# Scratch storage for the normalised residual term in the attention tail of the perceiver kernel

A Trainium2 kernel in raw Bass, reviewed for correctness before it was run.

## The reference

~~~python
import numpy as np
import jax
import jax.numpy as jnp
def _softmax(x, axis=-1):
    return jax.nn.softmax(x, axis=axis)
def _gelu(x):
    return jax.nn.gelu(x, approximate=True)
def _silu(x):
    return jax.nn.silu(x)
def _sigmoid(x):
    return jax.nn.sigmoid(x)
def _layernorm(x, axis=-1, eps=1e-05):
    m = jnp.mean(x, axis=axis, keepdims=True)
    v = jnp.var(x, axis=axis, keepdims=True)
    return (x - m) / jnp.sqrt(v + eps)
def _scatter_add(tgt, idx, src, axis=0):
    return tgt.at[idx].add(src)
def _segment_sum(src, seg, n):
    return jax.ops.segment_sum(src, seg, n)
kernel_name = 'mk_perceiver_d1_seqx_r4_73dd31'
def setup_inputs(seed: int=0):
    np.random.seed(seed)
    _w = jnp.asarray
    def _rec_inputs():
        import jax
        import jax.numpy as jnp
        _rk = jax.random.key(seed)
        x = -0.000125 + 0.9999 * jax.random.normal(jax.random.fold_in(_rk, 1), (1, 128, 512), jnp.float32)
        _lenS = 128 - jax.random.randint(jax.random.fold_in(_rk, 7), (1,), 0, max(1, 128 // 4) + 1, jnp.int32)
        _lenS2 = 12544 - jax.random.randint(jax.random.fold_in(_rk, 8), (1,), 0, max(1, 12544 // 4) + 1, jnp.int32)
        _ctx_2048P = jax.random.normal(jax.random.fold_in(_rk, 11), (1, 16, 512), jnp.float32)
        _ctx_2048c = jax.random.dirichlet(jax.random.fold_in(_rk, 511), 0.3 * jnp.ones((16,), jnp.float32), (1, 12544))
        _ctx_2048t = jnp.einsum('bsk,bkd->bsd', _ctx_2048c, _ctx_2048P)
        _ctx_2048t = _ctx_2048t * jax.lax.rsqrt(jnp.mean(jnp.square(_ctx_2048t)) + 1e-12) * 0.953939
        ctx_2048 = -1.52775e-05 + 0.999936 * (_ctx_2048t + 0.3 * jax.random.normal(jax.random.fold_in(_rk, 611), (1, 12544, 512), jnp.float32))
        _validS = jnp.arange(128)[None, :] < _lenS[:, None]
        _validS2 = jnp.arange(12544)[None, :] < _lenS2[:, None]
        _causal = jnp.tril(jnp.ones((128, 128), dtype=bool))
        mask_BxS2_ff1 = jnp.where(jnp.ones((1, 12544), dtype=bool), 1.0, 0.0).astype(jnp.float32)
        return (x, ctx_2048, mask_BxS2_ff1)
    x, ctx_2048, mask_BxS2_ff1 = _rec_inputs()
    def _L0_xattn_setup():
        import jax, jax.numpy as jnp
        import numpy as np
        H = 512
        NH = 16
        HD = H // NH
        FD = 64
        key = jax.random.key(seed)
        ks = jax.random.split(key, 12)
        B, S = (4, 1024)
        s = 1.0 / np.sqrt(H)
        sf = 1.0 / np.sqrt(HD)
        return {'query': jax.random.normal(ks[0], (B, S, H), jnp.float32), 'key': jax.random.normal(ks[1], (B, S, H), jnp.float32), 'value': jax.random.normal(ks[2], (B, S, H), jnp.float32), 'attention_mask': jnp.ones((B, S), jnp.float32), 'Wq': jax.random.normal(ks[3], (H, H), jnp.float32) * s, 'bq': jnp.zeros((H,), jnp.float32), 'Wk': jax.random.normal(ks[4], (H, H), jnp.float32) * s, 'bk': jnp.zeros((H,), jnp.float32), 'Wv': jax.random.normal(ks[5], (H, H), jnp.float32) * s, 'bv': jnp.zeros((H,), jnp.float32), 'Wqf': jax.random.normal(ks[6], (FD, HD), jnp.float32) * sf, 'Wkf': jax.random.normal(ks[7], (FD, HD), jnp.float32) * sf, 'Wo': jax.random.normal(ks[8], (H, H), jnp.float32) * s, 'bo': jnp.zeros((H,), jnp.float32)}
    _L0_xattn_all = _L0_xattn_setup()
    _L0_xattn_in = {k: v for k, v in _L0_xattn_all.items() if k in ('Wq', 'bq', 'Wk', 'bk', 'Wv', 'bv', 'Wqf', 'Wkf', 'Wo', 'bo')}
    del _L0_xattn_all
    def _L0_attn_setup():
        import jax, jax.numpy as jnp
        import numpy as np
        EPS = 1.1920929e-07
        def _rms(x):
            return x * jax.lax.rsqrt(jnp.mean(x * x, axis=-1, keepdims=True) + EPS)
        key = jax.random.key(seed)
        k0, k1, k2, k3 = jax.random.split(key, 4)
        B, S, D, DFF = (4, 512, 512, 2048)
        x = jax.random.normal(k0, (B, S, D), dtype=jnp.float32)
        w_qkv = jax.random.normal(k1, (3 * D, D), dtype=jnp.float32) * 0.02
        w_swiglu = jax.random.normal(k2, (2 * DFF, D), dtype=jnp.float32) * 0.02
        w_out = jax.random.normal(k3, (D, DFF), dtype=jnp.float32) * 0.02
        return {'x': x, 'w_qkv': w_qkv, 'w_swiglu': w_swiglu, 'w_out': w_out}
    _L0_attn_all = _L0_attn_setup()
    _L0_attn_in = {k: v for k, v in _L0_attn_all.items() if k in ('w_qkv', 'w_swiglu', 'w_out')}
    del _L0_attn_all
    def _L0_ffn_setup():
        import jax, jax.numpy as jnp
        import numpy as np
        DIM = 512
        HIDDEN = 2048
        NUM_EXPERTS = 2
        BATCH, SEQ = (4, 256)
        key = jax.random.key(seed)
        k1, k2, k3, k4 = jax.random.split(key, 4)
        x = jax.random.normal(k1, (BATCH, SEQ, DIM), dtype=jnp.float32)
        w_router = jax.random.normal(k2, (NUM_EXPERTS, DIM), dtype=jnp.float32) * (1.0 / np.sqrt(DIM))
        w_fc = jax.random.normal(k3, (NUM_EXPERTS, HIDDEN, DIM), dtype=jnp.float32) * (1.0 / np.sqrt(DIM))
        w_proj = jax.random.normal(k4, (NUM_EXPERTS, DIM, HIDDEN), dtype=jnp.float32) * (1.0 / np.sqrt(HIDDEN))
        return {'x': x, 'w_router': w_router, 'w_fc': w_fc, 'w_proj': w_proj}
    _L0_ffn_all = _L0_ffn_setup()
    _L0_ffn_in = {k: v for k, v in _L0_ffn_all.items() if k in ('w_router', 'w_fc', 'w_proj')}
    del _L0_ffn_all
    return {'x': x, 'ctx_2048': ctx_2048, 'mask_BxS2_ff1': mask_BxS2_ff1, 'L0_xattn_Wq': _L0_xattn_in['Wq'], 'L0_xattn_bq': _L0_xattn_in['bq'], 'L0_xattn_Wk': _L0_xattn_in['Wk'], 'L0_xattn_bk': _L0_xattn_in['bk'], 'L0_xattn_Wv': _L0_xattn_in['Wv'], 'L0_xattn_bv': _L0_xattn_in['bv'], 'L0_xattn_Wqf': _L0_xattn_in['Wqf'], 'L0_xattn_Wkf': _L0_xattn_in['Wkf'], 'L0_xattn_Wo': _L0_xattn_in['Wo'], 'L0_xattn_bo': _L0_xattn_in['bo'], 'L0_attn_w_qkv': _L0_attn_in['w_qkv'], 'L0_attn_w_swiglu': _L0_attn_in['w_swiglu'], 'L0_attn_w_out': _L0_attn_in['w_out'], 'L0_ffn_w_router': _L0_ffn_in['w_router'], 'L0_ffn_w_fc': _L0_ffn_in['w_fc'], 'L0_ffn_w_proj': _L0_ffn_in['w_proj']}
def reference(x, ctx_2048, mask_BxS2_ff1, L0_xattn_Wq, L0_xattn_bq, L0_xattn_Wk, L0_xattn_bk, L0_xattn_Wv, L0_xattn_bv, L0_xattn_Wqf, L0_xattn_Wkf, L0_xattn_Wo, L0_xattn_bo, L0_attn_w_qkv, L0_attn_w_swiglu, L0_attn_w_out, L0_ffn_w_router, L0_ffn_w_fc, L0_ffn_w_proj):
    import jax
    import jax.numpy as jnp
    def _L0_xattn_ref(query, key, value, attention_mask, Wq, bq, Wk, bk, Wv, bv, Wqf, Wkf, Wo, bo):
        import jax, jax.numpy as jnp
        import numpy as np
        H = 512
        NH = 16
        HD = H // NH
        FD = 64
        B, Sq, _ = query.shape
        Sk = key.shape[1]
        def heads(x, W, b, S):
            return (x @ W.T + b).reshape(B, S, NH, HD).transpose(0, 2, 1, 3)
        q = heads(query, Wq, bq, Sq)
        k = heads(key, Wk, bk, Sk)
        v = heads(value, Wv, bv, Sk)
        q_prime = jax.nn.relu(jnp.einsum('bhnd,fd->bhnf', q, Wqf))
        k_prime = jax.nn.relu(jnp.einsum('bhnd,fd->bhnf', k, Wkf))
        k_prime = k_prime * attention_mask[:, None, :, None]
        kv = jnp.einsum('bhnf,bhne->bhfe', k_prime, v)
        qkv = jnp.einsum('bhmf,bhfe->bhme', q_prime, kv)
        k_sum = jnp.sum(k_prime, axis=2)
        qk_sum = jnp.einsum('bhmf,bhf->bhm', q_prime, k_sum)[..., None]
        out = qkv / (qk_sum + 1e-08)
        out = out.transpose(0, 2, 1, 3).reshape(B, Sq, H)
        return out @ Wo.T + bo
    def _L0_attn_ref(x, w_qkv, w_swiglu, w_out):
        import jax, jax.numpy as jnp
        import numpy as np
        EPS = 1.1920929e-07
        def _rms(x):
            return x * jax.lax.rsqrt(jnp.mean(x * x, axis=-1, keepdims=True) + EPS)
        qkv = _rms(x) @ w_qkv.T
        q, k, v = jnp.split(qkv, 3, axis=-1)
        q = _rms(q)
        k = _rms(k)
        w = jnp.exp(k)
        kv_cum = jnp.cumsum(w * v, axis=1)
        w_cum = jnp.cumsum(w, axis=1)
        y = jax.nn.sigmoid(q) * (kv_cum / (w_cum + 1e-06))
        uv = y @ w_swiglu.T
        u, g = jnp.split(uv, 2, axis=-1)
        return x + u * jax.nn.silu(g) @ w_out.T
    def _L0_ffn_ref(x, w_router, w_fc, w_proj):
        import jax, jax.numpy as jnp
        import numpy as np
        DIM = 512
        HIDDEN = 2048
        NUM_EXPERTS = 2
        BATCH, SEQ = (4, 256)
        bsz, seq, dim = x.shape
        num_experts = w_router.shape[0]
        x_flat = x.reshape(-1, dim)
        logits = x_flat @ w_router.T
        probs = jax.nn.softmax(logits, axis=-1)
        top_idx = jnp.argmax(probs, axis=-1)
        top_weight = jnp.take_along_axis(probs, top_idx[:, None], axis=1)[:, 0]
        h = jnp.einsum('nd,ehd->enh', x_flat, w_fc)
        a = jnp.square(jnp.where(h >= 0, h, 0.5 * h))
        expert_out = jnp.einsum('enh,edh->end', a, w_proj)
        mask = (top_idx[None, :] == jnp.arange(num_experts)[:, None]).astype(x.dtype)
        out = jnp.einsum('end,en->nd', expert_out, mask * top_weight[None, :])
        return out.reshape(bsz, seq, dim)
    x = x + _L0_xattn_ref(_layernorm(x, axis=-1), ctx_2048, ctx_2048, mask_BxS2_ff1, L0_xattn_Wq, L0_xattn_bq, L0_xattn_Wk, L0_xattn_bk, L0_xattn_Wv, L0_xattn_bv, L0_xattn_Wqf, L0_xattn_Wkf, L0_xattn_Wo, L0_xattn_bo)
    x = x + _L0_attn_ref(_layernorm(x, axis=-1), L0_attn_w_qkv, L0_attn_w_swiglu, L0_attn_w_out)
    x = x + _L0_ffn_ref(_layernorm(x, axis=-1), L0_ffn_w_router, L0_ffn_w_fc, L0_ffn_w_proj)
    return x
_drawn_inputs = setup_inputs
def setup_inputs(seed=0):
    import zlib
    import numpy as np
    out = dict(_drawn_inputs(seed))
    spreads = {'L0_xattn_bq': (0.0, 0.8),
     'L0_xattn_bk': (0.0, 0.8),
     'L0_xattn_bv': (0.0, 0.1),
     'L0_xattn_bo': (0.0, 0.1)}
    factors = {'L0_attn_w_qkv': 8.0,
     'L0_attn_w_swiglu': 8.0,
     'L0_attn_w_out': 8.0,
     'L0_ffn_w_router': 6.656,
     'L0_ffn_w_fc': 6.157,
     'L0_ffn_w_proj': 5.406}
    for name, (base, spread) in spreads.items():
        noise = np.random.default_rng([zlib.crc32(name.encode()), seed]).standard_normal(out[name].shape)
        drawn = base * np.exp(spread * noise) if base else spread * noise
        out[name] = jnp.asarray(drawn.astype(out[name].dtype))
    for name, factor in factors.items():
        out[name] = (out[name] * factor).astype(out[name].dtype)
    return out
~~~

## The kernel before

This version failed with a data race:

~~~text
RaceCondition: Single-core race (core 0)
WRITE(eq) without proper synchronization with prior op READ(eq) which is DVE instruction #1120, but this WRITE is only synchronized with DVE instructions through #1118.
Prior Instruction I-2023 : DVE TensorTensor wait:S[vector_chain]>=12 out=[dt.float32@x1_set:[[512, 128], [1, 512]]] in=[dt.float32@x1_set:[[512, 128], [1, 512]], dt.float32@eq_set:[[512, 128], [1, 512]]] op=AluOpType.add  update:S[vector_chain]++1
Current Instruction I-556 : ACT Activation wait:S[qkv_done]>=1 out=[dt.float32@eq_set:[[512, 128], [1, 512]], dt.float32@stat_set+10:[[32, 128], [1, 1]]] in=[dt.float32@v_bank_set:[[512, 128], [1, 512]], 0, 0.04419417382415922, 0] func=ActivationFunctionType.Square  update:S[squares_ready]++1
~~~

Parts that the change does not touch are left out, as marked.

~~~python
import concourse.bass as bass
from concourse import mybir
from contextlib import ExitStack
P = 128
D = 512
KC = D // P
NH = 16
HD = D // NH
FD = 64
NF = NH * FD
S_CTX = 12544
CHUNK = 256
TILES = CHUNK // P
NC = S_CTX // CHUNK
NT = S_CTX // P
GRP = P // HD
NG = NH // GRP
GF = GRP * FD
NPAIR = NF // P
PAIR = 2 * HD
JOBS = 4
DFF = 2048
LN_EPS = 1e-5
RMS_EPS = 1.1920929e-07
DEN_EPS = 1e-8
CUM_EPS = 1e-6
QKV_AT, SWI_AT = 0, KC * 3 * D
EARLY = SWI_AT + KC * 2 * DFF
PIECE = 1024
NPIECE = EARLY // PIECE
STAGE = EARLY - 8 * PIECE
def perceiver_kernel(nc, x_in, ctx_in, mask_in, wq_in, bq_in, wk_in, bk_in, wv_in, bv_in, bdq_in, bdk_in,
                     bo_in, wo_in, early_in, wout_in, wr_in, fc_in, proj_in, ident_in, tri_in, fold_in, out):
    f32, f32r = mybir.dt.float32, mybir.dt.float32r
    ALU, ACT, AX = mybir.AluOpType, mybir.ActivationFunctionType, mybir.AxisListType
    ctx = ExitStack()
    with ctx:
        def sb(name, shape, dt=f32, where=ctx):
            return where.enter_context(nc.sbuf_tensor(name, shape, dt))
        def sem(name):
            return ctx.enter_context(nc.semaphore(name))
        early = sb("early", [P, EARLY])
        x_sb = sb("x_sb", [P, D])
        ident = sb("ident", [P, P])
        mask = sb("mask", [P, NT])
        bias_cols = sb("bias_cols", [P, 2 * KC])
        qf_T = sb("qf_T", [P, NPAIR, P])
        ksum_acc = sb("ksum_acc", [P, NF])
        stat = sb("stat", [P, 32])
        half = sb("half", [P, 1])
        rms_eps = sb("rms_eps", [P, 1])
        ones = sb("ones", [P, PAIR])
        den = sb("den", [P, NH])
        rden = sb("rden", [P, NH])
        logit = sb("logit", [P, 8])
        w_router = sb("w_router", [P, KC, 2])
        phase = ExitStack()
        wk_hi = sb("wk_hi", [P, KC, D], f32r, phase)
        wk_lo = sb("wk_lo", [P, KC, D], f32r, phase)
        ctx_raw = sb("ctx_raw", [P, KC, CHUNK], f32, phase)
        ctx_hi = sb("ctx_hi", [P, 2, KC, CHUNK], f32r, phase)
        ctx_lo = sb("ctx_lo", [P, 2, KC, CHUNK], f32r, phase)
        wv_hi = sb("wv_hi", [P, KC, D], f32r, phase)
        wv_lo = sb("wv_lo", [P, KC, D], f32r, phase)
        bd = sb("bd", [P, 2, P], f32r, phase)
        keys_2 = sb("keys_2", [P, 2, NPAIR, CHUNK], f32r, phase)
        fb = sb("fb", [P, 2, 2, P], f32, phase)
        kf = sb("kf", [P, TILES, NPAIR, P], f32, phase)
        kf_2 = sb("kf_2", [P, TILES, NPAIR, 2, P], f32r, phase)
        v_2 = sb("v_2", [P, TILES, NPAIR, 2, PAIR], f32r, phase)
        phase.close()
        kv_parts = sb("kv_parts", [P, NPAIR, 2, P])
        kv_k = sb("kv_k", [P, NPAIR, PAIR])
        ksum_k = sb("ksum_k", [P, NPAIR, PAIR])
        fold_eye = sb("fold_eye", [P, PAIR])
        bv = sb("bv", [P, D])
        bo = sb("bo", [P, D])
        tri = sb("tri", [P, P])
        w_o = sb("w_o", [P, KC, D])
        w_out = sb("w_out", [P, DFF // P, D])
        fc0 = sb("fc0", [P, KC, DFF])
        att = sb("att", [P, D])
        act_T = sb("act_T", [P, KC, P])
        x1 = sb("x1", [P, D])
        eq = sb("eq", [P, D])
        z1 = eq
        gate = sb("gate", [P, 2, D])
        hid = sb("hid", [P, 2, D])
        hid_T = sb("hid_T", [P, KC, P])
        wexp = kv_parts[:, 0:2, :, :].rearrange("p j x f -> p (j x f)")
        wval = kv_parts[:, 2:4, :, :].rearrange("p j x f -> p (j x f)")
        rcum = kv_parts[:, 4:6, :, :].rearrange("p j x f -> p (j x f)")
        hid_T2 = [hid_T, kv_parts[:, 0:2, :, :].rearrange("p j x f -> p (j x) f")]
        w_qkv = early[:, QKV_AT:SWI_AT].rearrange("p (k n) -> p k n", k=KC)
        w_swi = early[:, SWI_AT:EARLY].rearrange("p (k n) -> p k n", k=KC)
        late = early[:, SWI_AT:EARLY]
        proj0 = late[:, 0:KC * DFF].rearrange("p (k n) -> p k n", n=D)
        fc1 = late[:, KC * DFF:2 * KC * DFF].rearrange("p (k n) -> p k n", k=KC)
        def staged(at, n):
            return early[:, STAGE + at:STAGE + at + n]
        wq = staged(0, KC * D).rearrange("p (k n) -> p k n", k=KC)
        wk_raw = staged(KC * D, KC * D).rearrange("p (k n) -> p k n", k=KC)
        wv_raw = staged(2 * KC * D, KC * D).rearrange("p (k n) -> p k n", k=KC)
        z0 = staged(3 * KC * D, D)
        z0_T = staged(3 * KC * D + D, D).rearrange("p (k t) -> p k t", k=KC)
        q_T = staged(3 * KC * D + 2 * D, D).rearrange("p (k t) -> p k t", k=KC)
        bdq = staged(3 * KC * D + 3 * D, GF)
        bdk = staged(3 * KC * D + 3 * D + GF, P)
        def bank(name):
            return ctx.enter_context(nc.psum_tensor(name, [P, 512], f32))
        k_bank = bank("k_bank")
        v_bank = bank("v_bank")
        f_ps = [bank("f_ps0"), bank("f_ps1")]
        kv_ps = ctx.enter_context(nc.psum_tensor("kv_ps", [P, NPAIR, 2, P], f32))
        kv_bank = [kv_ps[:, 2 * b:2 * b + 2, :, :].rearrange("p a b c -> p (a b c)") for b in range(4)]
        k_ps, v_ps, down_ps = [k_bank[:, :], v_bank[:, :]], [kv_bank[1], kv_bank[2]], kv_bank[0]
        turn_ps = [kv_bank[3], f_ps[1]]
        num_ps, den_ps = kv_bank[0], v_bank
        x_loaded = sem("x_loaded")
        ident_loaded = sem("ident_loaded")
        wk_loaded = [sem("wk_loaded0"), sem("wk_loaded1")]
        bdk_loaded = sem("bdk_loaded")
        bias_loaded = sem("bias_loaded")
        wq_loaded = sem("wq_loaded")
        wv_loaded = sem("wv_loaded")
        mask_loaded = sem("mask_loaded")
        ctx_loaded = sem("ctx_loaded")
        early_loaded = sem("early_loaded")
        tail_small_loaded = sem("tail_small_loaded")
        fold_loaded = sem("fold_loaded")
        wout_loaded = sem("wout_loaded")
        wo_loaded = sem("wo_loaded")
        fc0_loaded = sem("fc0_loaded")
        proj0_loaded = sem("proj0_loaded")
        fc1_loaded = sem("fc1_loaded")
        proj1_loaded = sem("proj1_loaded")
        out_stored = sem("out_stored")
        consts_set = sem("consts_set")
        chain = sem("vector_chain")
        var_ready = sem("var_ready")
        rstd_ready = sem("rstd_ready")
        rms_eps_set = sem("rms_eps_set")
        square_eps = sem("square_eps")
        rms_ready = sem("rms_ready")
        wk_hi_ready = sem("wk_hi_ready")
        wk_lo_ready = sem("wk_lo_ready")
        bd_hi_ready = sem("bd_hi_ready")
        bd_lo_ready = sem("bd_lo_ready")
        wv_hi_ready = sem("wv_hi_ready")
        wv_lo_ready = sem("wv_lo_ready")
        z0_ready = sem("z0_ready")
        z0T_done = sem("z0T_done")
        z0T_ready = sem("z0T_ready")
        q_done = sem("q_done")
        q_ready = sem("q_ready")
        qf_done = sem("qf_done")
        qf_ready = sem("qf_ready")
        ctx_hi_ready = sem("ctx_hi_ready")
        ctx_lo_ready = sem("ctx_lo_ready")
        ctx0_lo_ready = sem("ctx0_lo_ready")
        k_done = sem("k_done")
        k_hi_ready = sem("k_hi_ready")
        k_lo_ready = sem("k_lo_ready")
        v_done = sem("v_done")
        v_hi_ready = sem("v_hi_ready")
        v_lo_ready = sem("v_lo_ready")
        f_done = sem("f_done")
        fb_ready = sem("fb_ready")
        fsum_ready = sem("fsum_ready")
        kf_ready = sem("kf_ready")
        kf_hi_ready = sem("kf_hi_ready")
        kf_lo_ready = sem("kf_lo_ready")
        ksum_added = sem("ksum_added")
        kv_done = sem("kv_done")
        ksumT_done = sem("ksumT_done")
        kv_left = [sem("kv_left0"), sem("kv_left1")]
        kvT_done = sem("kvT_done")
        kv_k_ready = [sem("kv_k_ready0"), sem("kv_k_ready1")]
        kv_zero = sem("kv_zero")
        ksum_ready = sem("ksum_ready")
        den_done = sem("den_done")
        num_done = sem("num_done")
        act_ready = sem("act_ready")
        actT_done = sem("actT_done")
        actT_ready = sem("actT_ready")
        o_done = sem("o_done")
        qkv_done = sem("qkv_done")
        squares_ready = sem("squares_ready")
        gateq_ready = sem("gateq_ready")
        expk_ready = sem("expk_ready")
        wval_ready = sem("wval_ready")
        cum_done = sem("cum_done")
        g_done = sem("g_done")
        u_done = sem("u_done")
        gateg_ready = sem("gateg_ready")
        hid_ready = sem("hid_ready")
        hidT_done = sem("hidT_done")
        hidT_ready = sem("hidT_ready")
        down_done = sem("down_done")
        logit_done = sem("logit_done")
        logit_neg_ready = sem("logit_neg_ready")
        expl_ready = sem("expl_ready")
        fc_done = sem("fc_done")
        fc_half_ready = sem("fc_half_ready")
        out_ready = sem("out_ready")
        block = ctx.enter_context(nc.Block())
        @block.sync
        def _(sp):
            sp.dma_start(x_sb[:, :], x_in).then_inc(x_loaded, 16)
            for b in range(2):
                sp.dma_start(wk_raw[:, :, b * CHUNK:(b + 1) * CHUNK], wk_in[:, :, b * CHUNK:(b + 1) * CHUNK])\
                  .then_inc(wk_loaded[b], 16)
                if b == 0:
                    sp.dma_start(ctx_raw[:, :, :], ctx_in[0, :, :, :]).then_inc(ctx_loaded, 16)
            sp.dma_start(ident[:, :], ident_in).then_inc(ident_loaded, 16)
            def load_chunk(c):
                sp.wait_ge(ctx_lo_ready, c)
                sp.dma_start(ctx_raw[:, :, :], ctx_in[c, :, :, :]).then_inc(ctx_loaded, 16)
            sp.wait_ge(ctx0_lo_ready, 1)
            load_chunk(1)
            sp.wait_ge(wv_lo_ready, 1)
            sp.wait_ge(bd_lo_ready, 1)
            sp.wait_ge(qf_done, 2)
            with sp.Fori(2, 2 + NPIECE) as c:
                load_chunk(c)
                sp.dma_start(early[:, bass.ds((c - 2) * PIECE, PIECE)], early_in[c - 2, :, :])\
                  .then_inc(early_loaded, 16)
            with sp.Fori(2 + NPIECE, NC) as c:
                load_chunk(c)
            sp.wait_ge(k_done, 2 * NC)
            sp.dma_start(fold_eye[:, :], fold_in).then_inc(fold_loaded, 16)
            sp.dma_start(bv[:, :], bv_in).then_inc(tail_small_loaded, 16)
            sp.dma_start(bo[:, :], bo_in).then_inc(tail_small_loaded, 16)
            sp.dma_start(tri[:, :], tri_in).then_inc(tail_small_loaded, 16)
            sp.dma_start(w_router[:, :, :], wr_in).then_inc(tail_small_loaded, 16)
            sp.wait_ge(kv_done, NT)
            sp.wait_ge(ksumT_done, 1)
            sp.dma_start(w_o[:, :, :], wo_in).then_inc(wo_loaded, 16)
            sp.dma_start(w_out[:, :, :], wout_in).then_inc(wout_loaded, 16)
            sp.dma_start(fc0[:, :, :], fc_in[0, :, :, :]).then_inc(fc0_loaded, 16)
            sp.wait_ge(u_done, 4)
            sp.dma_start(proj0, proj_in[0, :, :, :]).then_inc(proj0_loaded, 16)
            sp.dma_start(fc1, fc_in[1, :, :, :]).then_inc(fc1_loaded, 16)
            sp.wait_ge(down_done, 1)
            sp.dma_start(w_out[:, :, :], proj_in[1, :, :, :]).then_inc(proj1_loaded, 16)
            sp.wait_ge(out_ready, 1)
            sp.dma_start(out[0, :, :], hid[:, 0, :]).then_inc(out_stored, 16)
            sp.wait_ge(out_stored, 16)
        @block.gpsimd
        def _(pool):
            pool.memset(half[:, :], -0.5).then_inc(consts_set, 1)
            pool.memset(rms_eps[:, :], RMS_EPS).then_inc(rms_eps_set, 1)
            pool.memset(ones[:, :], 1.0).then_inc(consts_set, 1)
            pool.memset(ksum_acc[:, :], 0.0).then_inc(consts_set, 1)
            def rstd(n, col, m):
                pool.wait_ge(var_ready, n)
                pool.tensor_tensor(stat[:, col:col + m], stat[:, col:col + m],
                                   half[:, 0:1].to_broadcast([P, m]), ALU.pow).then_inc(rstd_ready, 1)
            def split_ctx_low(c, s):
                pool.wait_ge(ctx_hi_ready, c + 1)
                pool.tensor_tensor(ctx_lo[:, s, :, :], ctx_raw[:, :, :], ctx_hi[:, s, :, :].bitcast(f32),
                                   ALU.subtract).then_inc(ctx_lo_ready, 1)
            def add_features(n, t, first=False):
                pool.wait_ge(kf_ready, n + 1)
                pool.wait_ge(consts_set, 3) if first else pool.wait_ge(ksum_added, n)
                pool.tensor_tensor(ksum_acc[:, :].rearrange("p (j f) -> p j f", f=P),
                                   ksum_acc[:, :].rearrange("p (j f) -> p j f", f=P), kf[:, t, :, :], ALU.add)\
                    .then_inc(ksum_added, 1)
            def period(c, s, first=False, last=False, split=True):
# ... lines 270 to 277 left out
            pool.tensor_tensor(ctx_lo[:, 0, KC // 2:KC, :], ctx_raw[:, KC // 2:KC, :],
                               ctx_hi[:, 0, KC // 2:KC, :].bitcast(f32), ALU.subtract).then_inc(ctx_lo_ready, 1)
            split_ctx_low(1, 1)
            period(0, 0, first=True)
# ... lines 282 to 291 left out
            for i in range(2):
                pool.wait_ge(squares_ready, i + 1)
                pool.tensor_tensor(stat[:, 10 + i:11 + i], stat[:, 10 + i:11 + i], rms_eps[:, :], ALU.add)\
                    .then_inc(square_eps, 1)
                pool.wait_ge(square_eps, i + 1)
                pool.tensor_tensor(stat[:, 10 + i:11 + i], stat[:, 10 + i:11 + i], half[:, 0:1], ALU.pow)\
                    .then_inc(rms_ready, 1)
            rstd(3, 8, 1)
        @block.scalar
        def _(act):
            act.wait_ge(consts_set, 1)
            act.activation(stat[:, 31:32], half[:, :], ACT.Copy)
            act.dma_start(bias_cols[:, 0:KC], bq_in).then_inc(bias_loaded, 16)
            act.dma_start(bias_cols[:, KC:2 * KC], bk_in).then_inc(bias_loaded, 16)
# ... lines 306 to 402 left out
            act.wait_ge(qkv_done, 1)
            act.activation(eq[:, :], k_ps[1], ACT.Square, scale=D ** -0.5, accum_out=stat[:, 10:11])\
               .then_inc(squares_ready, 1)
            act.wait_ge(rms_ready, 1)
            act.activation(wexp, k_ps[1], ACT.Exp, scale=stat[:, 10:11]).then_inc(expk_ready, 1)
            act.wait_ge(qkv_done, 2)
            act.wait_ge(squares_ready, 1)
            act.activation(eq[:, :], k_ps[0], ACT.Square, scale=D ** -0.5, accum_out=stat[:, 11:12])\
               .then_inc(squares_ready, 1)
            act.wait_ge(squares_ready, 2)
            act.wait_ge(rms_ready, 2)
            act.activation(eq[:, :], k_ps[0], ACT.Sigmoid, scale=stat[:, 11:12]).then_inc(gateq_ready, 1)
            for n in range(DFF // D):
                act.wait_ge(g_done, n + 1)
# ... lines 417 to 428 left out
        def _(pe):
# ... lines 430 to 596 left out
            def hidden_turn(n):
                pe.wait_ge(hid_ready, n + 1)
                if n >= 2:
                    pe.wait_ge(hidT_ready, n - 1)
                transposes(f_ps[n % 2], hid[:, n % 2, :]).then_inc(hidT_done, 1)
            def hidden_down(n, w, at, first, last_one):
                pe.wait_ge(hidT_ready, n + 1)
# ... lines 604 to 618 left out
                if 1 <= n <= nd:
                    hidden_turn(n - 1)
            last.then_inc(down_done, 1)
            keep_warm(3)
            turn(4, att, turn_ps)
            pe.wait_ge(actT_ready, 8)
            for k in range(KC):
                last = pe.matmul(v_ps[0][:, 0:2], act_T[:, k, :], w_router[:, k, :], start=k == 0,
                                 stop=k == KC - 1)
            last.then_inc(logit_done, 1)
            pe.wait_ge(fc0_loaded, 16)
            for n in range(2 * nd + 2):
                if n < 2 * nd:
                    if n == nd:
                        pe.wait_ge(fc1_loaded, 16)
                    if n >= 2:
                        pe.wait_ge(hid_ready, nd + n - 1)
                    rows(k_ps[n % 2], act_T, fc0 if n < nd else fc1, (n % nd) * D).then_inc(fc_done, 1)
                if n >= 2:
                    m = n - 2
                    if m == 0:
                        pe.wait_ge(proj0_loaded, 16)
                    if m == nd:
                        pe.wait_ge(proj1_loaded, 16)
                    last = hidden_down(nd + m, proj0 if m < nd else w_out, (m % nd) * KC, m == 0,
                                       n == 2 * nd + 1)
                if 1 <= n <= 2 * nd:
                    hidden_turn(nd + n - 1)
            last.then_inc(down_done, 1)
        @block.vector
        def _(dve):
            links = [0]
            def link(ins):
                links[0] += 1
                ins.then_inc(chain, 1)
                dve.wait_ge(chain, links[0])
            halves = [slice(0, D // 2), slice(D // 2, D)]
            def layer_norm(n, dst, src, ready):
                link(dve.bn_stats(stat[:, 0:6], src))
                link(dve.bn_aggr(stat[:, 6:8], stat[:, 0:6]))
                dve.tensor_scalar(stat[:, 8:9], stat[:, 7:8], LN_EPS, None, ALU.add).then_inc(var_ready, 1)
                dve.wait_ge(rstd_ready, n)
                for cols in halves:
                    dve.tensor_scalar(dst[:, cols], src[:, cols], stat[:, 6:7], stat[:, 8:9],
                                      ALU.subtract, ALU.mult).then_inc(ready, 1)
            def keys_low(c, s, b):
                dve.wait_ge(k_hi_ready, 2 * c + b + 1)
                for g in (2 * b, 2 * b + 1):
                    for h in range(2):
                        rows, other = slice(PAIR * h, PAIR * (h + 1)), slice(PAIR * (1 - h), PAIR * (2 - h))
                        last = dve.scalar_tensor_tensor(
                            out=keys_2[other, s, 2 * g + h, :],
                            in0=k_bank[rows, (g % 2) * CHUNK:(g % 2 + 1) * CHUNK],
                            scalar=bias_cols[rows, KC + g:KC + g + 1],
                            in1=keys_2[rows, s, 2 * g + h, :].bitcast(f32), op0=ALU.add, op1=ALU.subtract)
                last.then_inc(k_lo_ready, 1)
            def values_low(n, t):
                dve.wait_ge(v_hi_ready, n + 1)
                dve.tensor_tensor(v_2[:, t, :, 1, :], v_bank[:, :].rearrange("p (j e) -> p j e", e=PAIR),
                                  v_2[:, t, :, 0, :].bitcast(f32), ALU.subtract).then_inc(v_lo_ready, 1)
            def features_sum(n, t, i, first):
                if i == 0 and not first:
                    dve.wait_ge(ksum_added, n - 1)
                    dve.wait_ge(kf_lo_ready, n - 1)
                dve.wait_ge(fb_ready, JOBS * n + i + 1)
                dve.tensor_tensor(kf[:, t, 2 * i:2 * i + 2, :],
                                  f_ps[i % 2][:, :].rearrange("p (j x f) -> p j x f", j=2, x=2)[:, :, 0, :],
                                  fb[:, i % 2, :, :], ALU.add).then_inc(fsum_ready, 1)
            def masked_features(n, t):
                dve.wait_ge(fsum_ready, JOBS * n + JOBS)
                dve.tensor_scalar(kf[:, t, :, :], kf[:, t, :, :], 0.0, mask[:, bass.ds(n, 1)], ALU.max, ALU.mult)\
                   .then_inc(kf_ready, 1)
            def features_low(n, t):
                dve.wait_ge(kf_hi_ready, n + 1)
                dve.tensor_tensor(kf_2[:, t, :, 1, :], kf[:, t, :, :], kf_2[:, t, :, 0, :].bitcast(f32), ALU.subtract)\
                   .then_inc(kf_lo_ready, 1)
            def period(c, s, first=False, last=False):
                for t in range(TILES):
                    n = TILES * c + t
                    features_sum(n, t, 0, first)
                    if not (first and t == 0):
                        features_low(n - 1, 1 - t)
                    features_sum(n, t, 1, False)
                    early_jobs = last and t == 1
                    if not early_jobs:
                        values_low(n, t)
                    for i in range(2, JOBS):
                        features_sum(n, t, i, False)
                    masked_features(n, t)
                    if early_jobs:
                        features_low(n, t)
                        values_low(n, t)
                    if not last:
                        keys_low(c + 1, 1 - s, t)
            dve.wait_ge(x_loaded, 16)
            layer_norm(1, z0, x_sb[:, :], z0_ready)
            for b in range(2):
                if b == 1:
                    dve.wait_ge(ctx_hi_ready, 1)
                    dve.tensor_tensor(ctx_lo[:, 0, 0:KC // 2, :], ctx_raw[:, 0:KC // 2, :],
                                      ctx_hi[:, 0, 0:KC // 2, :].bitcast(f32), ALU.subtract)\
                       .then_inc(ctx0_lo_ready, 1)
                cols = slice(b * CHUNK, (b + 1) * CHUNK)
                dve.wait_ge(wk_hi_ready, b + 1)
                dve.tensor_tensor(wk_lo[:, :, cols], wk_raw[:, :, cols], wk_hi[:, :, cols].bitcast(f32),
                                  ALU.subtract).then_inc(wk_lo_ready, 1)
            dve.wait_ge(z0T_done, 1)
            dve.tensor_copy(z0_T, f_ps[0][:, :].rearrange("p (k t) -> p k t", k=KC)).then_inc(z0T_ready, 1)
            dve.wait_ge(bd_hi_ready, 1)
            dve.tensor_tensor(bd[:, 1, :], bdk, bd[:, 0, :].bitcast(f32), ALU.subtract)\
               .then_inc(bd_lo_ready, 1)
            dve.wait_ge(wv_hi_ready, 1)
            dve.tensor_tensor(wv_lo[:, :, :], wv_raw, wv_hi[:, :, :].bitcast(f32), ALU.subtract)\
               .then_inc(wv_lo_ready, 1)
            dve.wait_ge(bias_loaded, 32)
            keys_low(0, 0, 0)
            dve.wait_ge(q_done, 1)
            for m in range(KC):
                last = dve.tensor_scalar(q_T[:, m, :], f_ps[1][:, m * P:(m + 1) * P], bias_cols[:, m:m + 1],
                                         None, ALU.add)
            last.then_inc(q_ready, 1)
            keys_low(0, 0, 1)
            for b in range(2):
                dve.wait_ge(qf_done, b + 1)
                dve.tensor_scalar(qf_T[:, 4 * b:4 * b + 4, :], kv_bank[b].rearrange("p (k t) -> p k t", k=4),
                                  0.0, None, ALU.max).then_inc(qf_ready, 1)
            dve.wait_ge(mask_loaded, 16)
            period(0, 0, first=True)
            with dve.Fori(1, NC - 2, 2) as c:
                period(c, 1)
                period(c + 1, 0)
            period(NC - 2, 1)
            period(NC - 1, 0, last=True)
            dve.wait_ge(kv_done, NT)
            for b in (2, 3):
                dve.tensor_copy(kv_parts[:, 2 * b:2 * b + 2, :, :], kv_ps[:, 2 * b:2 * b + 2, :, :])\
                   .then_inc(kv_left[1], 1)
            dve.wait_ge(den_done, 1)
            link(dve.tensor_copy(den[:, :], den_ps[:, :].rearrange("p (h e) -> p h e", h=NH)[:, :, 0]))
            link(dve.tensor_scalar(rden[:, :], den[:, :], DEN_EPS, None, ALU.add))
            link(dve.reciprocal(rden[:, :], rden[:, :]))
            def by_head(a):
                return a.rearrange("p (h e) -> p h e", h=NH)
            def per_head(a):
                return a.unsqueeze(2).to_broadcast([P, NH, HD])
            dve.wait_ge(tail_small_loaded, 16 * 4)
            link(dve.tensor_tensor(by_head(att[:, :]), by_head(bv[:, :]), per_head(den[:, :]), ALU.mult))
            dve.wait_ge(kv_zero, 2)
            dve.wait_ge(kvT_done, 2)
            for h in range(2):
                rows, cols = slice(FD * h, FD * (h + 1)), slice(HD * h, HD * (h + 1))
                last = dve.tensor_copy(kv_k[rows, 4:8, cols],
                                       f_ps[1][rows, 0:4 * PAIR].rearrange("p (j e) -> p j e", e=PAIR)[:, :, cols])
            last.then_inc(kv_k_ready[1], 1)
            dve.wait_ge(num_done, 1)
            link(dve.tensor_tensor(att[:, :], num_ps, att[:, :], ALU.add))
            for b in range(2):
                a = by_head(att[:, :])[:, b * NH // 2:(b + 1) * NH // 2, :]
                dve.tensor_tensor(a, a, per_head(rden[:, :])[:, b * NH // 2:(b + 1) * NH // 2, :], ALU.mult)\
                   .then_inc(act_ready, 1)
            def turned(n):
                for b in range(2):
                    dve.wait_ge(actT_done, 2 * n - 1 + b)
                    dve.tensor_copy(act_T[:, 2 * b:2 * b + 2, :],
                                    turn_ps[b][:, 0:2 * P].rearrange("p (k t) -> p k t", k=2))\
                       .then_inc(actT_ready, 1)
            turned(1)
            link(dve.tensor_tensor(x1[:, :], x_sb[:, :], bo[:, :], ALU.add))
            dve.wait_ge(o_done, 1)
            link(dve.tensor_tensor(x1[:, :], x1[:, :], k_ps[1], ALU.add))
            link(dve.bn_stats(stat[:, 0:6], x1[:, :]))
            link(dve.bn_aggr(stat[:, 6:8], stat[:, 0:6]))
            dve.tensor_scalar(stat[:, 8:9], stat[:, 7:8], LN_EPS, None, ALU.add)
            dve.tensor_scalar(stat[:, 9:10], stat[:, 7:8], 1.0 + RMS_EPS, RMS_EPS * LN_EPS, ALU.mult, ALU.add)\
               .then_inc(var_ready, 1)
            dve.wait_ge(rstd_ready, 2)
            for cols in halves:
                dve.tensor_scalar(att[:, cols], x1[:, cols], stat[:, 6:7], stat[:, 9:10], ALU.subtract, ALU.mult)\
                   .then_inc(act_ready, 1)
            turned(2)
            link(dve.tensor_scalar(z1[:, :], x1[:, :], stat[:, 6:7], stat[:, 8:9], ALU.subtract, ALU.mult))
            link(dve.tensor_tensor(x1[:, :], x1[:, :], z1[:, :], ALU.add))
            dve.wait_ge(cum_done, 1)
            link(dve.tensor_scalar(rcum, f_ps[0][:, :], CUM_EPS, None, ALU.add))
            link(dve.reciprocal(rcum, rcum))
            dve.wait_ge(qkv_done, 3)
            dve.tensor_tensor(wval, v_ps[0], wexp, ALU.mult).then_inc(wval_ready, 1)
            dve.wait_ge(gateq_ready, 1)
            link(dve.tensor_tensor(rcum, rcum, eq[:, :], ALU.mult))
            dve.wait_ge(cum_done, 2)
            for cols in halves:
                dve.tensor_tensor(att[:, cols], f_ps[1][:, cols], rcum[:, cols], ALU.mult).then_inc(act_ready, 1)
            turned(3)
            def hidden_turned(n):
                dve.wait_ge(hidT_done, n + 1)
                dve.tensor_copy(hid_T2[n % 2][:, :, :], f_ps[n % 2][:, :].rearrange("p (k t) -> p k t", k=KC))\
                   .then_inc(hidT_ready, 1)
            nd = DFF // D
            for n in range(nd):
                dve.wait_ge(gateg_ready, n + 1)
                e = gate[:, n % 2, :]
                link(dve.tensor_tensor(e, k_ps[n % 2], e, ALU.mult))
                dve.wait_ge(u_done, n + 1)
                dve.tensor_tensor(hid[:, n % 2, :], v_ps[n % 2], e, ALU.mult).then_inc(hid_ready, 1)
                hidden_turned(n)
            dve.wait_ge(down_done, 1)
            link(dve.tensor_tensor(x1[:, :], x1[:, :], down_ps, ALU.add))
            layer_norm(3, att[:, :], x1[:, :], act_ready)
            turned(4)
            dve.wait_ge(logit_done, 1)
            link(dve.tensor_copy(logit[:, 0:2], v_ps[0][:, 0:2]))
            link(dve.tensor_reduce(logit[:, 2:3], logit[:, 0:2], AX.X, ALU.max))
            dve.tensor_scalar(logit[:, 2:3], logit[:, 2:3], -1.0, None, ALU.mult).then_inc(logit_neg_ready, 1)
            dve.wait_ge(expl_ready, 1)
            link(dve.tensor_reduce(logit[:, 5:6], logit[:, 3:5], AX.X, ALU.add))
            link(dve.reciprocal(logit[:, 5:6], logit[:, 5:6]))
            link(dve.tensor_scalar(logit[:, 3:5], logit[:, 3:5], logit[:, 5:6], None, ALU.mult))
            link(dve.tensor_tensor(logit[:, 6:7], logit[:, 3:4], logit[:, 4:5], ALU.is_ge))
            link(dve.tensor_scalar(logit[:, 7:8], logit[:, 6:7], -1.0, 1.0, ALU.mult, ALU.add))
            link(dve.tensor_tensor(logit[:, 6:8], logit[:, 6:8], logit[:, 3:5], ALU.mult))
            for n in range(2 * nd):
                e = n // nd
                dve.wait_ge(fc_half_ready, n + 1)
                h = gate[:, n % 2, :]
                link(dve.tensor_tensor(h, k_ps[n % 2], h, ALU.max))
                dve.scalar_tensor_tensor(out=hid[:, n % 2, :], in0=h, scalar=logit[:, 6 + e:7 + e], in1=h,
                                         op0=ALU.mult, op1=ALU.mult).then_inc(hid_ready, 1)
                hidden_turned(nd + n)
            dve.wait_ge(down_done, 2)
            dve.tensor_tensor(hid[:, 0, :], x1[:, :], down_ps, ALU.add).then_inc(out_ready, 1)
def kernel(**inputs):
    import numpy as np
    import concourse.bacc as bacc
    from concourse.bass_utils import run_bass_kernel_spmd
    a = {k: np.asarray(v) for k, v in inputs.items()}
    def by_in(w):
        n_out, n_in = w.shape
        return w.T.reshape(n_in // P, P, n_out).transpose(1, 0, 2)
    def blocks(w, heads):
        b = np.zeros((HD * heads, FD * heads), w.dtype)
        for h in range(heads):
            b[HD * h:HD * (h + 1), FD * h:FD * (h + 1)] = w.T
        return b
    early = np.concatenate([by_in(a[n]).reshape(P, -1) for n in ("L0_attn_w_qkv", "L0_attn_w_swiglu")], axis=1)
    arrays = {
        "x": a["x"][0],
        "ctx": a["ctx_2048"][0].reshape(NC, CHUNK, KC, P).transpose(0, 3, 2, 1),
        "mask": a["mask_BxS2_ff1"][0].reshape(NT, P).T,
        "wq": by_in(a["L0_xattn_Wq"]),
        "bq": a["L0_xattn_bq"].reshape(KC, P).T,
        "wk": by_in(a["L0_xattn_Wk"]),
        "bk": a["L0_xattn_bk"].reshape(KC, P).T,
        "wv": by_in(a["L0_xattn_Wv"]),
        "bv": np.broadcast_to(a["L0_xattn_bv"], (P, D)),
        "bdq": blocks(a["L0_xattn_Wqf"], GRP),
        "bdk": np.tile(blocks(a["L0_xattn_Wkf"], 2), (2, 1)),
        "bo": np.broadcast_to(a["L0_xattn_bo"], (P, D)),
        "wo": by_in(a["L0_xattn_Wo"]),
        "early": early.reshape(P, NPIECE, PIECE).transpose(1, 0, 2),
        "wout": by_in(a["L0_attn_w_out"]),
        "wr": by_in(a["L0_ffn_w_router"]),
        "fc": np.stack([by_in(w) for w in a["L0_ffn_w_fc"]]),
        "proj": np.stack([by_in(w) for w in a["L0_ffn_w_proj"]]),
        "ident": np.eye(P, dtype=np.float32),
        "tri": np.triu(np.ones((P, P), np.float32)),
        "fold": np.tile(np.eye(PAIR, dtype=np.float32), (2, 1)),
    }
    arrays = {f"in_{k}": np.ascontiguousarray(v) for k, v in arrays.items()}
    nc = bacc.Bacc("TRN2", target_bir_lowering=False, num_devices=1)
    args = [nc.dram_tensor(k, v.shape, mybir.dt.from_np(v.dtype), kind="ExternalInput").ap()
            for k, v in arrays.items()]
    args.append(nc.dram_tensor("out_0", (1, P, D), mybir.dt.float32, kind="ExternalOutput").ap())
    perceiver_kernel(nc, *args)
    r = run_bass_kernel_spmd(nc, [arrays], core_ids=[0])
    return r.results[0]["out_0"]
~~~

## The change

The attention layer adds its layer-normed input back into the residual, and that normalised value needs a [128, 512] scratch buffer on the Vector engine. The scratch used to share `eq` with the Scalar engine's squares and sigmoid, and the two engines could meet there. The new version puts `z1` in `hid[:, 0, :]`, which the Vector engine itself fills later. No SBUF, wait or semaphore is added.

~~~diff
--- before.py
+++ after.py
@@ -82,11 +82,11 @@
         att = sb("att", [P, D])
         act_T = sb("act_T", [P, KC, P])
         x1 = sb("x1", [P, D])
         eq = sb("eq", [P, D])
-        z1 = eq
         gate = sb("gate", [P, 2, D])
         hid = sb("hid", [P, 2, D])
+        z1 = hid[:, 0, :]
         hid_T = sb("hid_T", [P, KC, P])
         wexp = kv_parts[:, 0:2, :, :].rearrange("p j x f -> p (j x f)")
         wval = kv_parts[:, 2:4, :, :].rearrange("p j x f -> p (j x f)")
         rcum = kv_parts[:, 4:6, :, :].rearrange("p j x f -> p (j x f)")
@@ -795,10 +795,10 @@
             for cols in halves:
                 dve.tensor_scalar(att[:, cols], x1[:, cols], stat[:, 6:7], stat[:, 9:10], ALU.subtract, ALU.mult)\
                    .then_inc(act_ready, 1)
             turned(2)
-            link(dve.tensor_scalar(z1[:, :], x1[:, :], stat[:, 6:7], stat[:, 8:9], ALU.subtract, ALU.mult))
-            link(dve.tensor_tensor(x1[:, :], x1[:, :], z1[:, :], ALU.add))
+            link(dve.tensor_scalar(z1, x1[:, :], stat[:, 6:7], stat[:, 8:9], ALU.subtract, ALU.mult))
+            link(dve.tensor_tensor(x1[:, :], x1[:, :], z1, ALU.add))
             dve.wait_ge(cum_done, 1)
             link(dve.tensor_scalar(rcum, f_ps[0][:, :], CUM_EPS, None, ALU.add))
             link(dve.reciprocal(rcum, rcum))
             dve.wait_ge(qkv_done, 3)
~~~

## The check

The check is the build for the chip, then a run in the instruction-level simulator with its race detector on. The run must end, and the outputs must be finite and agree with the reference within bounds. The ways it can end:

A. it passes
B. a data race: two accesses to the same memory (SBUF, PSUM or DRAM) that nothing orders, a PSUM bank conflict among them
C. a semaphore race: a wait that different increments can meet, or an increment or clear that is not ordered with a wait and can change what the wait sees
D. deadlock or hang: instructions wait on each other for ever, whether the build finds the cycle, the simulator stops, or the run times out
E. NaN or inf turns up in an output or on the way
F. wrong values: finite, but they differ from the reference by more than the check allows
G. a read of memory that was never written or still holds another tile's data, or an access out of bounds
H. the build refuses the kernel: no space, an operand or instruction that the hardware rules do not allow, or a check of the builder such as low-precision accumulation
I. the chip stops the program with an error

## The review, before the run

**The old conflict.** `turned(2)` ends with the `actT_ready` that PE needs for the qkv rows, so ACT knows the DVE only up to that copy (#1118). The `z1` write and the `x1 += z1` read are #1119 and #1120, and they raced with ACT's first Square into `eq`. `eq` is now written only by ACT and read once by DVE, after `dve.wait_ge(gateq_ready, 1)`. ACT's three writes of `eq` are separated by `squares_ready` >= 1 and >= 2.

**New home, later users.** `hid[:, 0, :]` is next written by DVE at n = 0 of the hidden loop. The `z1` write and the `x1` add that reads it are both wrapped in `link`, so they have completed before any later DVE instruction. PE reads `hid` only in `hidden_turn`, after `pe.wait_ge(hid_ready, n + 1)`, and `z1` does not increment `hid_ready`. ACT is not seen to touch `hid`. The output DMA reads it after `out_ready`.

**New home, earlier users.** `hid` lies over memory released by `phase.close()`. Counting bytes per partition from the start of that region:
- `kv_parts` through `x1` end at 97024, `eq` ends at 99072 and `gate` at 103168.
- `hid[:, 0, :]` is therefore 103168 to 105216.
- `v_2` spans 97280 to 105472, so the overlap is with its t = 1 half.

PE's reads of `v_2` are covered by `dve.wait_ge(kv_done, NT)`. ACT's high-part writes are covered by `v_hi_ready` in `values_low`. The low-part writes are DVE's own, and `dve.wait_ge(kv_done, NT)` covers them too, since PE reads `v_2` only after `v_lo_ready`.

`eq` (97024 to 99072) overlaps `kf_2` and `v_2`, and ACT is now its first tail writer. It gets there through `qkv_done`, behind PE's in-order reads and the DVE work before them.

**Accesses after the old stopping point:**
- `stat`: ACT and Pool use columns 10 and 11, DVE uses 0 to 9. Pool's add and pow are separated by `square_eps`, and ACT waits for `rms_ready` 1 and 2. Pool's `rms_eps` memset precedes the `ksum_acc` memset, which Pool has already awaited with `consts_set` >= 3.
- `wexp`, `wval`, `rcum`: three disjoint slices of `kv_parts`. DVE waits for `kvT_done` 2 and `cum_done` 1 before reusing its slices, and ACT arrives through `qkv_done`.
- `f_ps[1]`: it holds the second cumulative sum and then the second half of turn 3. That half should start only after the second `act_ready`, when both DVE reads are finished. The body of `turn` is not shown.
- `hid_T2`: the turn of block n is issued after the down product of block n-1, so `hidT_done` n+1 covers the reuse from n-2.
- `hid` parity: block n's write follows `hidT_done` n-1, taken in `hidden_turned(n-2)`.
- FFN banks: `rows(k_ps[n % 2], ...)` waits for `hid_ready` nd+n-1, so DVE and ACT have left that bank and that `gate` half.
- `w_out` is reloaded after `down_done` 1, and `late` after `u_done` 4.

**Counts and deadlock.** The change adds no increments. The link count is the same: the `x1 += z1` add still waits for 12. Pool takes `var_ready` 3 after the two square rounds, and DVE produces it after `down_done` 1. No cycle appears.

**Shapes and values.** `z1` is a [128, 512] fp32 view, the same shape as before. The calls now use `z1` directly, without a second slicing. `x + LN(x)` is what the reference adds. Column 9, `var*(1+E) + E*eps`, is the exact combined LN and RMS denominator. Allocations are unchanged, so space is as before.

**Least trust.** The tail code that is not shown deserves it: PE's `keep_warm` target bank, the waits in the g/u loop, and ACT's gate and expert loops. The earlier run may have stopped before reaching them. The visible neighbours use consistent reuse waits.

Chances: A 0.81, B 0.09, C 0.01, D 0.02, E 0.01, F 0.04, G 0.01, H 0.005, I 0.005.

Forecast: A

## The result

The version passed the check.

## Why

**What the two runs decide.** The earlier run stopped on ACT's first Square, which writes `eq` and `stat+10` and waits for `qkv_done` >= 1. The unordered prior access was the DVE add `out=x1, in=[x1, eq]`, DVE instruction #1120. The only change moves `z1` from `eq` to `hid[:, 0, :]`, with no wait or semaphore added, and the new version passes. So the shared buffer was the whole of that fault.

**Why the old placement was not ordered.** PE's qkv code is not shown; the report fits PE starting the qkv products once `turned(2)` has posted its `actT_ready`. In code order the two `z1` instructions come after that copy. This fits the report, where ACT was synchronised through #1118 and the read was #1120. Nothing later in the DVE stream reaches ACT before its first Square.

**The new home.** Both instructions that touch `z1` are on DVE, and both are inside `link(...)`. The second can start only when `vector_chain` reaches 12. Counting the links in code order (2 in the first layer norm, then 9 more up to the second `bn_aggr`) makes the `z1` write the twelfth, as the report's `wait:S[vector_chain]>=12` shows. Without that link the add could read stale data. The Trainium skill's page "VectorE: DVE Perf Modes" says a same-engine read after write is not made safe by the pipeline drain.

**Later users of `hid`.** The next writer is DVE itself, `dve.tensor_tensor(hid[:, n % 2, :], v_ps[n % 2], e, ALU.mult)`, after the linked add. PE reads it after `pe.wait_ge(hid_ready, n + 1)`, which `z1` does not raise. The output DMA waits for `out_ready`.

**Earlier users of that memory.** `hid[:, 0, :]` lies over the t = 1 half of `v_2`, freed by `phase.close()`. Moving `z1` makes DVE's first write there earlier than before. `dve.wait_ge(kv_done, NT)` already covers PE's 98 rounds of reads, and `values_low` waited for ACT's high parts.

**What is left in `eq`.** In the tail code shown, ACT writes it three times, separated by `act.wait_ge(squares_ready, 1)` and `act.wait_ge(squares_ready, 2)`. DVE reads it once, after `dve.wait_ge(gateq_ready, 1)`. `eq` also overlaps the end of `kf_2` and the start of `v_2`, and ACT is now its first tail writer. It arrives through `qkv_done`, behind PE's in-order reads and the DVE work of the key and value phase.

**Slips that would have broken it (not run).** Putting `z1` into the `wexp` slice would repeat the same kind of race, since ACT writes `wexp` with Exp after waiting for `qkv_done` 1 and `rms_ready` 1, and neither is shown to follow the `x1` add. Dropping the wait for `gateq_ready` would let DVE read `eq` before the sigmoid is in it.

**Not settled.** The earlier run stopped at the race, so this pass is the first evidence shown for everything after it. Several PE, ACT and Pool blocks are left out above. The pass says they were ordered in this run, but not by which lines. The margin to the value bounds is not shown.

## On a chip

No chip run is shown. The Trainium skill's page "ScalarE: Activation LUTs" gives measured errors of up to 165 ULP for exp, and the margin inside the check's bounds is unknown. The ordering of `z1` rests on semaphores in the code rather than on timing.

## The review in hindsight

The forecast was right. The deciding step was to split the question in two: who still touches `eq`, and who owned the new bytes before and after. For the first, it found that `eq` is now "written only by ACT and read once by DVE, after `dve.wait_ge(gateq_ready, 1)`". For the second, it did not stop at the name `hid`. It counted bytes past `phase.close()`, placed `hid[:, 0, :]` at 103168 to 105216, found the overlap with the t = 1 half of `v_2`, and closed it with `dve.wait_ge(kv_done, NT)`.

It also saw the side effect on the old buffer: ACT becomes the first tail writer of `eq`, so its path back to the old readers had to hold on its own.

The largest part of its remaining doubt, 0.09 on a further race, was placed on code that the earlier run had perhaps never reached and that is not shown. That was a fair reserve. One line is incomplete: it gives `stat` columns 0 to 9 to DVE alone, but Pool's `rstd` also rewrites columns 8 and 9, handed over by `var_ready` and `rstd_ready`. That does not change the conclusion.

## What to carry to other kernels

When a race is cured by moving a scratch value to another buffer, check three things: later users of the new buffer, earlier owners of the same bytes if memory is reused, and who becomes the first writer of the old buffer. If the same engine fills the new buffer next, that later write adds no cross-engine hazard by itself, but other engines' and DMAs' earlier accesses to those bytes must still be ordered before the moved write. A write and a read on that one engine still need a wait or an explicit drain between them. A run that stopped at a race says nothing about the code behind it, so review that code as if it were new.
